# A change to a kernel

A Trainium2 kernel in raw Bass. Each change is traced through the code before it is run; then its result is given, and at the end why.

## The inputs

From the reference program:

~~~python
kernel_name = 'mk_xattn_ffn_d4_seqx_r8_77b4ba'
~~~

The reference program's inputs, by name, type and shape:

~~~text
x: float32 [16, 64, 512]
ctx_4096: float32 [16, 64, 512]
mask_1x1xSxS2_ff0: float32 [1, 1, 64, 64]
L0_xattn_Wq: float32 [64, 64]
L0_xattn_bq: float32 [64]
L0_xattn_Wk: float32 [64, 64]
L0_xattn_bk: float32 [64]
L0_xattn_Wv: float32 [64, 64]
L0_xattn_bv: float32 [64]
L0_xattn_Wo: float32 [64, 64]
L0_xattn_bo: float32 [64]
L0_ffn_A: float32 [8, 16, 512]
L0_ffn_B: float32 [8, 512, 16]
L0_ffn_Wr: float32 [8, 512]
L0_ffn_br: float32 [8]
L1_xattn_Wq: float32 [1536, 512]
L1_xattn_Wk: float32 [384, 512]
L1_xattn_Wv: float32 [384, 512]
L1_xattn_Wo: float32 [512, 1536]
L1_ffn_A: float32 [4, 16, 512]
L1_ffn_B: float32 [4, 512, 16]
L1_ffn_Wr: float32 [4, 512]
L2_xattn_q_proj_w: float32 [4096, 512]
L2_xattn_k_proj_w: float32 [1024, 512]
L2_xattn_v_proj_w: float32 [1024, 512]
L2_xattn_o_proj_w: float32 [512, 4096]
L2_xattn_q_norm_w: float32 [128]
L2_xattn_k_norm_w: float32 [128]
L2_ffn_W_base: float32 [512, 512]
L2_ffn_b_base: float32 [512]
L2_ffn_W_router: float32 [8, 512]
L2_ffn_b_router: float32 [8]
L2_ffn_lora_A: float32 [8, 512, 16]
L2_ffn_lora_B: float32 [8, 16, 512]
L3_xattn_Wq: float32 [512, 4096]
L3_xattn_Wk: float32 [512, 1024]
L3_xattn_Wv: float32 [512, 1024]
L3_xattn_Wo: float32 [4096, 512]
L3_xattn_q_norm_w: float32 [128]
L3_xattn_k_norm_w: float32 [128]
L3_ffn_weight_packed: int32 [4096, 32]
L3_ffn_weight_scales: float32 [4096]
L3_ffn_weight_zeros: float32 [4096]
L3_ffn_bias: float32 [512]
~~~

## The kernel

This version passes the check below. Parts that the changes do not touch are left out, as marked.

~~~python
from contextlib import ExitStack
import numpy as np
import concourse.bass as bass
from concourse import mybir
ALU = mybir.AluOpType
ACT = mybir.ActivationFunctionType
AX = mybir.AxisListType
F32 = mybir.dt.float32
F32R = mybir.dt.float32r
I32 = mybir.dt.int32
P = 128
D = 512
KD = D // P
B, S = 16, 64
T = B * S // P
HG = 4
NB = 2
W0 = 16
H0 = 8
PAD0 = W0 // 2
KW = D + W0
# ... lines 22 to 44 left out
def build(nc, a):
# ... lines 46 to 48 left out
    F0 = Experts(8, 16, False, 2, 0)
# ... lines 50 to 54 left out
    steps0 = [(p, w) for p in range(2) for w in range(W0)]
    direct = lambda p, w: w >= W0 - 2 or (p == 0 and w < 2)
# ... lines 57 to 69 left out
    with ExitStack() as ctx:
        used = nc.sbuf_usable_end - nc.sbuf_bytes_remaining
        def at(name, shape, dt, offset):
            n = int(np.prod(shape[1:])) * 4
            return nc.alloc_sbuf_tensor_at(name, shape, dt, offset=offset), offset + (n + 31) // 32 * 32
# ... lines 75 to 79 left out
        w_at = o
# ... lines 81 to 109 left out
        xn = [None, None]
        for s in range(2):
            xn[s], o = at(f"xn{s}", [P, D], F32, o)
        bias, o = at("bias_rows", [P, D], F32, o)
        bias_at = o
        o += 256
        work = o
        qkh = [None, None]; vh = [None] * 4; vl = [None] * 4
        sq, o = at("squares", [P, QC], F32, work)
# ... lines 119 to 123 left out
        qT, o = at("qT", [P, HG * P], F32, o)
        kT, o = at("kT", [P, 2 * P], F32, o)
# ... lines 126 to 136 left out
        assert o <= nc.sbuf_usable_end, o - nc.sbuf_usable_end
        lr, o = at("low_logits", [P, T, 136], F32, work)
        gated, o = at("gated", [P, T, P], F32, o)
        gT, o = at("gatedT", [P, T, P], F32, o)
        Bf, o = at("expert_out", [P, D], F32, o)
        z, o = at("z", [P, T, 8], F32, o)
        z2, o = at("z2", [P, T, 8], F32, o)
        z3, o = at("z3", [P, T, 8], F32, o)
        zr, o = at("zr", [P, T], F32, o)
        zs, o = at("zs", [P, T], F32, o)
        zt, o = at("zt", [P, T], F32, o)
        pair, o = at("pairs", [P, T, 8, 8], F32, o)
        pair2, o = at("pairs2", [P, T, 4, 4], F32, o)
        gates, o = at("gates", [P, T, 8], F32, o)
        assert o <= nc.sbuf_usable_end
        packed, o = at("packed", [P, 4, 256], I32, wo_at)
        low4, o = at("low4", [P, 4, 256], I32, o)
        wdq, o = at("w_dequant", [P, 4, 8, 32, 2], F32, o)
        assert o <= w_end
        wsc, o = at("w_scales", [P, 4, 8], F32, bias_at)
        wze, o = at("w_zeros", [P, 4, 8], F32, o)
        WQh[2], o = at("f0_hi", [P, KD, F0.cols], F32R, w_at)
        WQl[2], o = at("f0_lo", [P, KD, F0.cols], F32R, o)
        ctxn, _ = at("ctxn", [P, T, D], F32, o)
        o_bh, o = at("o_by_head", [P, HD, D], F32, o)
        assert o <= wo0_at
        ctxT, o = at("ctxT", [P, KD, B * S], F32, wo0_at)
        v0_at = o
        V0, o = at("v_padded", [P, T, KW], F32, o)
        o_l0, _ = at("o_l0", [P, T, D], F32, o)
        K0, o = at("k_padded", [P, T, KW], F32, o)
        E0, o = at("head_sum", [P, 2, 32], F32, o)
        w0, o = at("w_l0", [P, 4, P], F32, o)
        b0, o = at("b_l0", [P, 4], F32, o)
# ... lines 171 to 189 stand in the diff
            ps[name] = ctx.enter_context(nc.psum_tensor("ps_" + name, [P, 512], F32))
        sems = {}
        def sem(name):
            if name not in sems:
                sems[name] = ctx.enter_context(nc.semaphore(name))
            return sems[name]
        STEP = {
            "pe": ["kv_mm", "q_mm", "qkT_mm", "s_mm", "pT_mm", "av_mm", "y_mm"],
            "act": ["v_hi", "qT_ev", "exp", "pT_hi", "oT_hi", "squared"],
            "dve": ["v_lo", "hat", "hat_k", "kT_ev", "smax", "ssub", "ssum", "srec", "prob", "pT_lo", "oT_lo", "x_add", "sumsq", "meansq"],
            "pool": ["rnorm"],
        }
        block = ctx.enter_context(nc.Block())
        def prime(eng, who):
            for name in STEP[who]:
                eng.sem_inc(sem(name), START)
        def tile_of(H, k, t, s):
            return H[:, k, 2 * t:2 * t + 2, :, s].rearrange("p b j -> p (b j)")
        def row(t3, i):
            return t3[:, bass.ds(i, 1), :].rearrange("p a b -> p (a b)")
        def bh_rows(t):
            r = 32 * (t % 4) + 16 * (t // 4)
            return slice(r, r + 16)
        e_bank = lambda j: ps[("s", "pT", "oT")[j % 3]]
        out_bank = lambda t: ps[("s", "pT", "oT", "y")[t % 4]]
        def lr_bank(t, cols):
            return ps["kT"][:, 256 * t:256 * t + cols] if t < 2 else ps[("s", "pT")[t % 2]][:, 0:cols]
        def dense_bank(t):
            return ps["qT"] if t == 0 else ps[("y", "oT", "kT")[(t - 1) % 3]]
        def norm_bank(phase, t):
            if phase % 2:
                return ps[("q", "kv")[t % 2]]
            return ps[("s", "pT", "qT", "kT", "s", "pT", "s", "pT")[t]]
        @block.sync
        def _(sp):
            sp.dma_start(w0[:, :, :], a["w0"]).then_inc(sem("w0_in"), 16)
            sp.dma_start(b0[:, :], a["b0"]).then_inc(sem("b0_in"), 16)
            for h in range(T // 2):
                sp.dma_start(ctxn[:, 2 * h:2 * h + 2, :], a["ctx"][2 * h * P:2 * (h + 1) * P, :].rearrange("(t p) d -> p t d", p=P))\
                    .then_inc(sem(f"ctx_in{h}"), 16)
            sp.dma_start(E0[:, :, :], a["head_sum"]).then_inc(sem("e_in"), 16)
# ... lines 231 to 237 left out
            sp.dma_start(bias[:, :], a["f2_bias"].partition_broadcast(P)).then_inc(sem("small_in"), 16)
# ... lines 239 to 248 left out
            def load_group(l, g, name):
                for c in range(KD):
                    load(c, l.c0 + g * CHUNKS + c, a[name + "_qkv"][bass.ds(g, 1), c].rearrange("o p n -> (o p) n"))
                for c in range(2):
                    load(c, l.c0 + g * CHUNKS + KD + c,
                         a[name + "_o"][bass.ds(g, 1), :, c * STG:c * STG + l.o_cols(c)].rearrange("o p n -> (o p) n"))
            for c in range(2):
                load(c, F0.c0 + c, a["f0_ar"][c])
            sp.wait_ge(sem("pads"), 2)
            for t in range(T):
                sp.wait_ge(sem("v_ev"), t + 1)
                for k in range(4):
                    sp.dma_start(Vb[bh_rows(t), 2 * k:2 * k + 2, :], V0[32 * k:32 * k + 32, t, :]).then_inc(sem("vb_in"), 16)
            for c in range(2, KD):
                load(c, F0.c0 + c, a["f0_ar"][c])
# ... lines 264 to 273 left out
            for g in range(0, L1.groups):
                load_group(L1, g, "l1")
            load_experts(F1, a["f1_ar"])
            sp.wait_ge(sem("x_add"), L1.end)
            sp.dma_start(Bf[0:F1.er, :], a["f1_b"]).then_inc(sem("ff_in"), 16)
            for g in range(0, L2.groups):
                load_group(L2, g, "l2")
            load_experts(F2, a["f2_ar"])
            sp.wait_ge(sem("x_add"), L2.end)
            sp.dma_start(Bf[:, :], a["f2_b"]).then_inc(sem("ff_in"), 16)
            for g in range(0, L3.groups):
                load_group(L3, g, "l3")
            sp.wait_ge(sem("bias_add"), T)
            sp.dma_start(bias[:, :], a["f3_bias"].partition_broadcast(P)).then_inc(sem("bias_in"), 16)
            sp.wait_ge(sem("y_mm"), L3.end - T)
            sp.dma_start(packed[:, :, :], a["packed"].rearrange("(t p) c -> p t c", p=P)).then_inc(sem("pk_in"), 16)
            for t in range(T):
                sp.wait_ge(sem("dense_add"), T + t + 1)
                sp.dma_start(a["out"][t * P:(t + 1) * P, :], X[:, t, :]).then_inc(sem("out"), 16)
            sp.wait_ge(sem("out"), 16 * T)
# ... lines 294 to 300 stand in the diff
                    pe.matmul(out, sh, mh, start=(k == 0), stop=False)
                    pe.matmul(out, sh, ml, start=False, stop=False)
                    last = pe.matmul(out, sl, mh, start=False, stop=(k == n - 1))
                return last
            def norm_T(phase, t):
                pe.wait_ge(sem("ln_xn"), phase * T + t + 1)
                last_user = t - 2 if phase % 2 or t >= 6 else t - 4
                if last_user >= 0:
                    pe.wait_ge(sem("ln_lo"), (phase - 1) * T + last_user + 1)
                bank = norm_bank(phase, t)
                for k in range(KD):
                    last = pe.transpose(bank[:, k * P:(k + 1) * P], xn[t % 2][:, k * P:(k + 1) * P], ident[:, :])
# ... lines 313 to 349 stand in the diff
                    if direct(p, w):
                        pe.wait_ge(sem("pv"), j + 1)
                    else:
                        pe.wait_ge(sem("pair"), pair_no[j] + 1)
                    for d in range(4):
                        if j == W0:
                            pe.wait_ge(sem("acc_ev"), d + 1)
                        pe.matmul(ps_acc[:, d, :], ident[:, :], prod_of[j % RING][:, d, :], start=(w == 0),
                                  stop=(w == W0 - 1), skip_group_check=True).then_inc(sem("acc_mm"), 1)
                def weight_sum(w):
                    pe.wait_ge(sem("e_exp"), w + 1)
                    pe.matmul(ps["y"][:, :], ident[:, :], dots[:, w, :], start=(w == 0), stop=(w == W0 - 1),
                              skip_group_check=True).then_inc(sem("e_sum"), 1)
                def out(t):
                    pe.wait_ge(sem(f"o_in{t}"), 64)
                    if t >= 4:
                        pe.wait_ge(sem("x_l0"), t - 3)
                    pe.matmul(out_bank(t)[:, :], w0[:, 3, :], o_l0[:, t, :], start=True, stop=True).then_inc(sem("y_l0"), 1)
                pe.wait_ge(sem("small_in"), SMALL)
                pe.wait_ge(sem("e_cast"), 1)
                for j in added:
                    if j == W0:
                        for w in range(W0 // 2, W0):
                            weight_sum(w)
                    add_products(j)
                    if j < W0 and added.index(j) < W0 // 2:
# ... lines 376 to 381 left out
            def dequantised_T(k):
                pe.wait_ge(sem("wdq"), 2)
                bank = ps[("qT", "kT", "s", "pT")[k]]
                wk = wdq[:, :, :, :, :].rearrange("p t g j e -> p t (g j e)")
                for o_ in range(4):
                    last = pe.transpose(bank[:, o_ * P:(o_ + 1) * P], wk[:, o_, k * P:(k + 1) * P], ident[:, :])
                last.then_inc(sem("wdq_T"), 1)
            def experts(f, phase, index, x_done, part=None):
# ... lines 390 to 395 left out
                products = lambda t, c: [(tile_of(HTh, k, t, 1), tile_of(HTl, k, t, 1), wh[:, k, c], wl[:, k, c])
                                         for k in range(KD)]
                def low_rank(t):
                    if cols:
# ... lines 400 to 402 left out
                        passes(lr_bank(t, cols), products(t, slice(off, off + cols)))\
                            .then_inc(sem("lr_mm"), 1)
                def dense(t):
                    if off:
# ... lines 407 to 409 left out
                        elif t == 1:
                            pe.wait_ge(sem("x_add"), x_done)
                        elif t == 3 and f is not None:
                            pe.wait_ge(sem("lr_ev"), index * T + 2)
                        passes(dense_bank(t)[:, :], products(t, slice(0, D))).then_inc(sem("dense_mm"), 1)
                def gates_T(h):
                    pe.wait_ge(sem("gated"), 2 * index + h + 1)
                    for j in range(4):
                        last = pe.transpose(ps[("qT", "kT")[h]][0:f.er, j * P:j * P + P],
                                            gated[:, 4 * h + j, 0:f.er], ident[:, :])
                    last.then_inc(sem("gT_mm"), 1)
                def expand(t):
# ... lines 422 to 424 left out
                    pe.matmul(ps[("oT", "y", "q", "kv")[t % 4]][:, :], gT[0:f.er, t, :], Bf[0:f.er, :],
# ... lines 426 to 437 left out
                elif index == 0:
# ... lines 439 to 471 left out
            def attention(l, phase, fill):
                d, cols = l.d, l.cols
                def project(n, t, slot, g):
# ... lines 475 to 479 left out
                    for j in range(l.tiles):
# ... lines 481 to 484 left out
                        last = passes(ps["kv"][:, j * 2 * d:(j + 1) * 2 * d],
                                      [(st_(HTh, k), st_(HTl, k), WQh[slot][:, k, HG * d:cols],
                                        WQl[slot][:, k, HG * d:cols]) for k in range(KD)])
                    last.then_inc(sem("kv_mm"), 1)
# ... lines 489 to 493 left out
                def transpose_qk(n):
# ... lines 495 to 498 left out
                    for h in range(HG):
                        pe.transpose(ps["qT"][0:d, h * P:(h + 1) * P], hat[:, h * d:(h + 1) * d], ident[:, :])
                    for j in range(l.tiles):
                        last = pe.transpose(ps["kT"][0:d, j * P:(j + 1) * P],
                                            hat[:, (HG + j) * d:(HG + j + 1) * d], ident[:, :])
                    last.then_inc(sem("qkT_mm"), 1)
                def scores(n):
# ... lines 506 to 508 left out
                    for hp in range(2):
                        for b in range(NB):
                            c = (hp * NB + b) * l.keys
                            last = pe.matmul(ps["s"][:, c:c + l.keys], qT[0:d, (b * 2 + hp) * P:(b * 2 + hp + 1) * P],
                                             kT[0:d, b * l.keys:(b + 1) * l.keys], start=True, stop=True)
                    last.then_inc(sem("s_mm"), 1)
                def transpose_p(n):
                    pe.wait_ge(sem("prob"), n + 1)
                    pe.wait_ge(sem("pT_lo"), n)
                    if l.tiles == 2:
                        for b in range(NB):
                            for hp in range(2):
                                c = (hp * NB + b) * P
                                last = pe.transpose(ps["pT"][:, (b * 2 + hp) * P:(b * 2 + hp + 1) * P],
                                                    sc[:, c:c + P], ident[:, :])
                    else:
                        for hp in range(2):
                            last = pe.transpose(ps["pT"][:, hp * P:(hp + 1) * P], sc[:, hp * P:(hp + 1) * P],
                                                ident[:, :])
                    last.then_inc(sem("pT_mm"), 1)
                def values(n, v):
# ... lines 530 to 532 left out
                    if l.tiles == 2:
                        for b in range(NB):
                            c = slice(b * 2 * P, (b + 1) * 2 * P)
                            last = passes(ps["oT"][0:d, c], [(vh[v][:, b * d:(b + 1) * d], vl[v][:, b * d:(b + 1) * d],
                                                              pTh[:, c], pTl[:, c])])
                    else:
                        last = passes(ps["oT"][0:d, :], [(vh[v][:, 0:d], vl[v][:, 0:d], pTh[:, :], pTl[:, :])])
                    last.then_inc(sem("av_mm"), 1)
# ... lines 541 to 566 left out
                for i in range(0, l.groups // 2):
                    for s in range(2 * T):
# ... lines 569 to 582 left out
                        if s < 2 * T - 2:
                            full_step()
                            continue
# ... lines 586 to 610 left out
            experts(F0, 1, 0, 0)
# ... lines 612 to 620 left out
        def _(act):
            prime(act, "act")
            act.sem_inc(sem("dots_ev"), 2)
# ... lines 624 to 634 left out
            def cut_experts(f, only=None):
                n = f.cols + (D if f.dense else 0)
                for c in range(KD) if only is None else (only,):
                    cut_hi(c, f.c0 + c, WQh[f.slot][:, c, 0:n], P, n)
            def cut_chunk(l, c, slot, g=None):
                k = l.c0 + c + (0 if g is None else g * CHUNKS)
                if c < KD:
                    cut_hi(c, k, WQh[slot][:, c, 0:l.cols], P, l.cols)
                else:
                    n = l.o_cols(c - KD)
                    cut_hi(c, k, WOh[slot][:, 2 * (c - KD):2 * (c - KD) + n // D, :].rearrange("p h n -> p (h n)"),
                           P, n)
            def norm_x(phase, t):
                act.wait_ge(sem("ln_shift"), 2 * phase + t // 4 + 1)
                if t >= 2:
                    act.wait_ge(sem("ln_T"), (phase - 1) * T + t - 1)
                act.activation(xn[t % 2][:, :], X[:, t, :], ACT.Identity, bias=shift[:, t:t + 1],
                               scale=rstd[:, t:t + 1]).then_inc(sem("ln_xn"), 1)
            def norm_hi(phase, t):
                act.wait_ge(sem("ln_T"), (phase - 1) * T + t + 1)
                copy(HTh[:, :, 2 * t:2 * t + 2, :, 1], norm_bank(phase, t)[:, :].rearrange("p (k b j) -> p k b j", k=KD, b=NB))\
# ... lines 656 to 672 stand in the diff
                def first_weights(w):
                    if w < 6:
                        act.wait_ge(sem("e_sub"), w // 2 + 1)
                    else:
                        act.wait_ge(sem("e_sub_pool"), w - 5)
                    if w >= 3:
                        act.wait_ge(sem("pv"), w - 2)
                    exp_of(w, e_bank(w)[:, :]).then_inc(sem("e_ps"), 1)
                    exp_of(w, dots[:, w, :]).then_inc(sem("e_exp"), 1)
                def second_weights(w):
                    act.wait_ge(sem("e_exp"), w + 1)
                    act.wait_ge(sem("pv"), W0 + w - 2)
                    copy(e_bank(W0 + w)[:, :], dots[:, w, :]).then_inc(sem("e_ps"), 1)
                def acc_out(d):
                    act.wait_ge(sem("acc_mm"), 4 * (added.index(W0) - 1) + d + 1)
                    copy(o_bh[:, d, :], ps_acc[:, d, :]).then_inc(sem("acc_ev"), 1)
                for w in range(W0):
                    dots_out(w)
                    if w == 2:
                        act.wait_ge(sem("small_in"), SMALL)
                        copy(ident_r[:, :], ident[:, :]).then_inc(sem("e_cast"), 1)
                    if 4 <= w < 4 + KD:
                        cut_experts(F0, w - 4)
                for w in range(W0):
                    first_weights(w)
                for w in range(W0):
# ... lines 699 to 705 left out
            def experts(f, phase, cuts):
# ... lines 707 to 715 left out
                def gates_T(h):
                    act.wait_ge(sem("gT_mm"), 2 * index + h + 1)
                    copy(gT[0:f.er, 4 * h:4 * h + 4, :].rearrange("p t n -> p (t n)"),
                         ps[("qT", "kT")[h]][0:f.er, :]).then_inc(sem("gT_ev"), 1)
# ... lines 720 to 750 left out
            def dequantised_hi(k):
                act.wait_ge(sem("wdq_T"), k + 1)
                copy(WQh[1][:, k, 0:D], ps[("qT", "kT", "s", "pT")[k]][:, :]).then_inc(sem("wdq_hi"), 1)
            def attention(l, f, phase):
                d = l.d
                def v_and_squares(n, v):
                    act.wait_ge(sem("kv_mm"), n + 1)
                    act.wait_ge(sem("av_mm"), n - 3)
                    kv = ps["kv"][:, 0:l.tiles * 2 * d].rearrange("p (j c) -> p j c", j=l.tiles)
                    if l.norm_eps is not None:
                        act.wait_ge(sem("sumsq"), n - NORM0)
                        act.activation(sq[:, HG * d:(HG + l.tiles) * d].rearrange("p (j c) -> p j c", j=l.tiles),
                                       kv[:, :, 0:d], ACT.Square)
                    copy(vh[v][:, 0:l.tiles * d].rearrange("p (j c) -> p j c", j=l.tiles), kv[:, :, d:2 * d])\
# ... lines 765 to 768 left out
                def qT_out(n):
                    act.wait_ge(sem("qkT_mm"), n + 1)
                    act.wait_ge(sem("s_mm"), n)
                    copy(qT[0:d, :].rearrange("p (b h q) -> p h b q", b=NB, h=HG),
                         ps["qT"][0:d, :].rearrange("p (h b q) -> p h b q", h=HG, b=NB)).then_inc(sem("qT_ev"), 1)
# ... lines 774 to 777 left out
                def pT_out(n):
                    act.wait_ge(sem("pT_mm"), n + 1)
                    act.wait_ge(sem("av_mm"), n)
                    if l.tiles == 2:
                        copy(pTh[:, :], ps["pT"][:, :]).then_inc(sem("pT_hi"), 1)
                    else:
                        for b in range(NB):
                            last = copy(pTh[b * S:(b + 1) * S, b * 2 * P:(b + 1) * 2 * P],
                                        block_of(b))
                        last.then_inc(sem("pT_hi"), 1)
                def block_of(b):
                    return ps["pT"][b * S:(b + 1) * S, 0:2 * P]
                by_head = lambda v: v[0:d, :].rearrange("p (h b q) -> p b h q", h=HG, b=NB)
                from_batch = lambda v: v[0:d, :].rearrange("p (b h q) -> p b h q", b=NB, h=HG)
                def oT_out(n):
                    act.wait_ge(sem("av_mm"), n + 1)
                    act.wait_ge(sem("y_mm"), n)
                    if not l.packed:
                        copy(by_head(oTh), from_batch(ps["oT"])).then_inc(sem("oT_hi"), 1)
                        return
                    copy(by_head(oTh)[:, :, 0:3], from_batch(ps["oT"])[:, :, 0:3])
                    for c in range(3):
                        last = copy(oTh[d:P, c * P:(c + 1) * P].rearrange("p (b q) -> p b q", b=NB), tail_of(c))
                    last.then_inc(sem("oT_hi"), 1)
                def tail_of(c):
                    return ps["oT"][c * 32:(c + 1) * 32, :].rearrange("p (b h q) -> p h b q", b=NB, h=HG)[:, 3]
# ... lines 804 to 815 left out
                for i in range(0, l.groups // 2):
                    for s in range(2 * T):
# ... lines 818 to 840 left out
                        if 0 <= c < CHUNKS:
# ... lines 842 to 845 left out
                            else:
# ... lines 847 to 849 left out
                                if c < KD and f is not None:
                                    if i > last_i - 1:
                                        act.wait_ge(sem("y_mm"), n - 1)
                                        cut_experts(f, c)
# ... lines 854 to 885 left out
            experts(F0, 1, cuts)
# ... lines 887 to 900 left out
        def _(pool):
# ... lines 902 to 912 left out
            def cut_experts(f, chunks=range(KD)):
                n = f.cols + (D if f.dense else 0)
                for c in chunks:
                    cut_lo(c, f.c0 + c, WQl[f.slot][:, c, 0:n], WQh[f.slot][:, c, 0:n], P, n)
# ... lines 917 to 925 left out
            def norm_rstd(phase, h):
                tt = slice(4 * h, 4 * h + 4)
                pool.wait_ge(sem("ln_mv"), phase * T + 4 * h + 4)
                if phase:
                    pool.wait_ge(sem("ln_xn"), (phase - 1) * T + 4 * h + 4)
                pool.tensor_scalar(ve[:, tt], mv[:, tt, 1], LNEPS, None, ALU.add).then_inc(sem("ln_ve"), 1)
                pool.tensor_scalar(mneg[:, tt], mv[:, tt, 0], -1.0, None, ALU.mult).then_inc(sem("ln_ve"), 1)
                pool.wait_ge(sem("ln_ve"), 4 * phase + 2 * h + 2)
                pool.tensor_tensor(rstd[:, tt], ve[:, tt], mhalf[:, 0:4], ALU.pow).then_inc(sem("ln_rstd"), 1)
                pool.wait_ge(sem("ln_rstd"), 2 * phase + h + 1)
                pool.tensor_tensor(shift[:, tt], mneg[:, tt], rstd[:, tt], ALU.mult).then_inc(sem("ln_shift"), 1)
            def attention(l, f, phase):
# ... lines 938 to 948 left out
                for i in range(0, l.groups // 2):
                    for s in range(2 * T):
# ... lines 951 to 956 left out
                                norms(n + 2)
                        c = s % T - 1
                        if 0 <= c < CHUNKS:
                            slot = slots[(s // T + 1) % 2]
                            if s < T:
                                cut_chunk(l, c, slot, i * 2 + 1)
                            else:
                                if i < last_i:
                                    cut_chunk(l, c, slot, i * 2 + 2)
                                if c < KD and f is not None:
                                    if i > last_i - 1:
                                        cut_experts(f, (c,))
                        if s == 2 * T - 4:
                            if i > last_i - 1:
                                norm_rstd(phase + 1, 0)
                norm_rstd(phase + 1, 1)
            def add_bias(phase, tiles):
                for t in tiles:
                    pool.wait_ge(sem("ln_xn"), phase * T + t + 1)
# ... lines 976 to 982 stand in the diff
            def pair_sum(j):
                pool.wait_ge(sem("pv"), j + 2)
                even, odd = prod_of[j % RING], prod_of[j % RING + 1]
                pool.tensor_tensor(even[:, :, :], even[:, :, :], odd[:, :, :], ALU.add).then_inc(sem("pair"), 1)
            def over_sum(k):
                pool.wait_ge(sem("acc_ev"), 2 * k + 2)
                pool.wait_ge(sem("rec"), 1)
                oo = o_bh[:, 2 * k:2 * k + 2, :]
                pool.tensor_tensor(oo, oo, rec[:, :].unsqueeze(1).to_broadcast([P, 2, D]), ALU.mult).then_inc(sem("o_first"), 1)
            for j in pair_no:
                if j == W0 + 10:
                    over_sum(0)
                    over_sum(1)
                pair_sum(j)
            norm_rstd(1, 0)
            norm_rstd(1, 1)
            def cut_ctx(c):
                pool.wait_ge(sem("ctx_hi"), c + 1)
                sub(HTl[:, c, :, :, 0], ctxT[:, c, :].rearrange("p (b j) -> p b j", b=B),
# ... lines 1002 to 1031 left out
        def _(dve):
# ... lines 1033 to 1050 left out
            def windowed_attention():
                for pad in (K0, V0):
                    dve.memset(pad[:, :, 0:PAD0], 0.0)
                    dve.memset(pad[:, :, PAD0 + D:KW], 0.0).then_inc(sem("pads"), 1)
                dve.memset(mx0[:, :], -3.0e38).then_inc(sem("max_l0"), 1)
                dve.wait_ge(sem("b0_in"), 16)
                def v_out(t):
                    dve.wait_ge(sem("l0_mm"), 2 * t + 2)
                    dve.tensor_scalar(V0[:, t, PAD0:PAD0 + D], ps[("q", "kv", "s", "qT", "kT", "pT")[(2 * t + 1) % 6]][:, :],
                                      b0[:, 2:3], None, ALU.add).then_inc(sem("v_ev"), 1)
                def norm_x(t):
                    dve.wait_ge(sem("ln_shift"), t // 4 + 1)
                    if t >= 2:
                        dve.wait_ge(sem("l0_mm"), 2 * T + t - 1)
                    dve.tensor_scalar(xn[t % 2][:, :], X[:, t, :], mv[:, t, 0:1], rstd[:, t:t + 1],
                                      ALU.subtract, ALU.mult).then_inc(sem("ln_xn"), 1)
                for t in range(T):
                    if t < 4:
                        v_out(t)
                    dve.wait_ge(sem(f"x_in{t // 2}"), 16)
                    stats(t)
                    if t == 3:
                        mean_var(0, 0)
                    elif t == 5:
                        v_out(4)
                        v_out(5)
                        norm_x(0)
                        norm_x(1)
                    elif t == 7:
                        mean_var(0, 1)
                        v_out(6)
                        v_out(7)
# ... lines 1083 to 1111 stand in the diff
                        mx0[:, :].unsqueeze(1).to_broadcast([P, 2, D])).then_inc(sem("e_sub"), 1)
                def weighted(j):
                    p, w = steps0[j]
                    dve.wait_ge(sem("e_ps"), j + 1)
                    if j >= RING:
                        name, count = released[j - RING]
                        dve.wait_ge(sem(name), count)
                    dve.tensor_tensor(prod_of[j % RING][:, :, :], e_bank(j)[:, :].unsqueeze(1).to_broadcast([P, 4, D]),
                                      Vb[:, 4 * p:4 * p + 4, w:w + D], ALU.mult).then_inc(sem("pv"), 1)
                def over_sum(k):
                    dve.wait_ge(sem("acc_mm"), 4 * (len(added) - 1) + 2 * k + 2)
                    dve.tensor_tensor(o_bh[:, 4 + 2 * k:6 + 2 * k, :], ps_acc[:, 2 * k:2 * k + 2, :],
                                      rec[:, :].unsqueeze(1).to_broadcast([P, 2, D]), ALU.mult).then_inc(sem("o_last"), 1)
                def x_update(t):
                    dve.wait_ge(sem("y_l0"), t + 1)
                    dve.scalar_tensor_tensor(X[:, t, :], out_bank(t)[:, :], b0[:, 3:4], X[:, t, :], ALU.add, ALU.add)\
                        .then_inc(sem("x_l0"), 1)
                def stats_l0(t):
                    dve.wait_ge(sem("x_l0"), t + 1)
                    stats(t)
                dve.wait_ge(sem("vb_in"), 16 * 4 * T)
                for j in range(2 * W0):
                    weighted(j)
                    if j == W0 + 6:
                        dve.wait_ge(sem("e_sum"), W0)
# ... lines 1137 to 1149 left out
            def gating(f, index, h, meanwhile=lambda: None):
                e = f.e
                tt = slice(4 * h, 4 * h + 4)
# ... lines 1153 to 1155 left out
                logits = lr[:, tt, f.er:f.er + e]
                over_e = lambda v: v[:, tt].unsqueeze(2).to_broadcast([P, 4, e])
                zv, ev, wv, gv = z[:, tt, 0:e], z2[:, tt, 0:e], z3[:, tt, 0:e], gates[:, tt, 0:e]
                pv, qv = pair[:, tt, 0:e, 0:e], pair2[:, tt, :, :]
                r1, s1, t1 = zr[:, tt], zs[:, tt], zt[:, tt]
                as_j = lambda v: v.unsqueeze(2).to_broadcast([P, 4, e, e])
                as_e = lambda v: v.unsqueeze(3).to_broadcast([P, 4, e, e])
                if index != 1:
                    link(dve.tensor_tensor(zv, logits, rb[index // 2][:, 0:e].unsqueeze(1).to_broadcast([P, 4, e]), ALU.add))
                if index == 0:
# ... lines 1166 to 1169 left out
                    link(dve.tensor_reduce(s1, ev, AX.X, ALU.add))
                    link(dve.reciprocal(t1, s1))
                    link(dve.scalar_tensor_tensor(gv, ev, e * 32.0 / 16.0, over_e(zt), ALU.mult, ALU.mult))
                elif index == 1:
# ... lines 1174 to 1177 left out
                    link(dve.tensor_tensor(qv, qv,
                                           tri[:, :].rearrange("p (a b) -> p a b", a=e).unsqueeze(1).to_broadcast([P, 4, e, e]),
                                           ALU.mult))
                    link(dve.tensor_tensor(pv, pv, qv, ALU.add))
                    link(dve.tensor_reduce(wv, pv, AX.X, ALU.add))
                    meanwhile()
                    dve.wait_ge(sem("gate_exp"), 2 + h + 1)
                    link(dve.scalar_tensor_tensor(ev, wv, 1.5, ev, ALU.is_lt, ALU.mult))
                    link(dve.tensor_reduce(s1, ev, AX.X, ALU.add))
                    link(dve.reciprocal(t1, s1))
                    link(dve.scalar_tensor_tensor(gv, ev, 4.0, over_e(zt), ALU.mult, ALU.mult))
                else:
# ... lines 1190 to 1192 left out
                    link(dve.tensor_reduce(wv, pv, AX.X, ALU.add))
                    link(dve.tensor_scalar(wv, wv, 1.0, None, ALU.is_lt))
                    dve.tensor_reduce(r1, wv, AX.X, ALU.add)
                    link(dve.tensor_tensor(ev, wv, zv, ALU.mult))
                    link(dve.tensor_reduce(s1, ev, AX.X, ALU.add))
                    link(dve.reciprocal(t1, r1))
                    link(dve.scalar_tensor_tensor(s1, s1, -1.0, t1, ALU.add, ALU.mult))
                    link(dve.tensor_tensor(ev, zv, over_e(zs), ALU.subtract))
                    link(dve.tensor_scalar(gv, ev, 0.0, None, ALU.max))
                dve.tensor_tensor(gated[:, tt, 0:f.er].rearrange("p t (e r) -> p t e r", e=e),
                                  lr[:, tt, 0:f.er].rearrange("p t (e r) -> p t e r", e=e),
                                  gv.unsqueeze(3).to_broadcast([P, 4, e, f.r]), ALU.mult).then_inc(sem("gated"), 1)
            def dense_add(n_dense, tiles):
                for t in tiles:
                    dve.wait_ge(sem("dense_mm"), n_dense + t + 1)
                    dve.wait_ge(sem("bias_add"), n_dense + t + 1)
                    dve.tensor_tensor(X[:, t, :], X[:, t, :], dense_bank(t)[:, :], ALU.add)\
                        .then_inc(sem("dense_add"), 1)
            def experts(f, phase):
                index = (phase - 1) // 2
                dense = (lambda *tiles: dense_add(0, tiles)) if f.dense else (lambda *tiles: None)
                def x_update(t):
                    dve.wait_ge(sem("ff_mm"), index * T + t + 1)
                    dve.tensor_tensor(X[:, t, :], X[:, t, :], ps[("oT", "y", "q", "kv")[t % 4]][:, :], ALU.add)\
# ... lines 1217 to 1256 left out
            def attention(l, norm_w, phase, dequantise=None):
                d, keys = l.d, l.keys
                nq = HG + l.tiles
                def v_rest(n, v):
                    dve.wait_ge(sem("v_hi"), n + 1)
                    kv = ps["kv"][:, 0:l.tiles * 2 * d].rearrange("p (j c) -> p j c", j=l.tiles)
                    sub(vl[v][:, 0:l.tiles * d].rearrange("p (j c) -> p j c", j=l.tiles), kv[:, :, d:2 * d],
                        vh[v][:, 0:l.tiles * d].rearrange("p (j c) -> p j c", j=l.tiles).bitcast(F32))\
                        .then_inc(sem("v_lo"), 1)
                def sum_squares(n):
# ... lines 1267 to 1270 left out
                    dve.tensor_reduce(ss[:, 0:nq], sq[:, 0:nq * d].rearrange("p (h c) -> p h c", h=nq), AX.X, ALU.add)\
# ... lines 1272 to 1274 left out
                    dve.tensor_scalar(ms[:, 0:nq], ss[:, 0:nq], 1.0 / d, l.norm_eps, ALU.mult, ALU.add)\
                        .then_inc(sem("meansq"), 1)
                def hats(n, p):
# ... lines 1278 to 1280 left out
                    kv = ps["kv"][:, 0:l.tiles * 2 * d].rearrange("p (j c) -> p j c", j=l.tiles)[:, :, 0:d]
                    k_out = qkh[p][:, HG * d:nq * d].rearrange("p (j c) -> p j c", j=l.tiles)
                    if l.norm_eps is None:
                        dve.tensor_copy(k_out, kv).then_inc(sem("hat_k"), 1)
                        dve.tensor_copy(qkh[p][:, 0:HG * d], ps["q"][:, 0:HG * d]).then_inc(sem("hat"), 1)
                    else:
                        dve.wait_ge(sem("rnorm"), n - NORM0 + 1)
                        dve.tensor_tensor(k_out, kv, rs[:, HG:nq].unsqueeze(2).to_broadcast([P, l.tiles, d]), ALU.mult)\
                            .then_inc(sem("hat_k"), 1)
                        dve.tensor_tensor(qkh[p][:, 0:HG * d].rearrange("p (h c) -> p h c", h=HG),
                                          ps["q"][:, 0:HG * d].rearrange("p (h c) -> p h c", h=HG),
                                          rs[:, 0:HG].unsqueeze(2).to_broadcast([P, HG, d]), ALU.mult)\
                            .then_inc(sem("hat"), 1)
                def kT_out(n):
                    dve.wait_ge(sem("qkT_mm"), n + 1)
                    dve.wait_ge(sem("s_mm"), n)
                    src = ps["kT"][0:d, 0:l.tiles * P]
                    if norm_w is None:
                        dve.tensor_copy(kT[0:d, 0:l.tiles * P], src).then_inc(sem("kT_ev"), 1)
                    else:
                        dve.tensor_scalar(kT[0:d, 0:l.tiles * P], src, norm_w, None, ALU.mult).then_inc(sem("kT_ev"), 1)
# ... lines 1302 to 1304 left out
                def score_rest(n):
                    dve.wait_ge(sem("s_mm"), n + 1)
                    dve.wait_ge(sem("pT_mm"), n)
                    if l.masked:
                        dve.scalar_tensor_tensor(s3, p3, l.scale, mask[:, :].unsqueeze(1).to_broadcast([P, 4, keys]),
                                                 ALU.mult, ALU.add).then_inc(sem("masked"), 1)
# ... lines 1311 to 1317 left out
                def probs(n):
                    dve.wait_ge(sem("exp"), n + 1)
                    dve.tensor_reduce(ssum[:, :], s3, AX.X, ALU.add).then_inc(sem("ssum"), 1)
# ... lines 1321 to 1323 left out
                    dve.tensor_tensor(s3, s3, over_k(srec), ALU.mult).then_inc(sem("prob"), 1)
                def pT_rest(n):
                    dve.wait_ge(sem("pT_hi"), n + 1)
                    if l.tiles == 2:
                        sub(pTl[:, :], ps["pT"][:, :], pTh[:, :].bitcast(F32)).then_inc(sem("pT_lo"), 1)
                    else:
                        for b in range(NB):
                            c = slice(b * 2 * P, (b + 1) * 2 * P)
                            r = slice(b * S, (b + 1) * S)
                            last = sub(pTl[r, c], ps["pT"][r, 0:2 * P], pTh[r, c].bitcast(F32))
                        last.then_inc(sem("pT_lo"), 1)
                by_head = lambda v: v[0:d, :].rearrange("p (h b q) -> p b h q", h=HG, b=NB)
                from_batch = lambda v: v[0:d, :].rearrange("p (b h q) -> p b h q", b=NB, h=HG)
                def oT_rest(n):
                    dve.wait_ge(sem("oT_hi"), n + 1)
                    if not l.packed:
                        sub(by_head(oTl), from_batch(ps["oT"]), by_head(oTh).bitcast(F32)).then_inc(sem("oT_lo"), 1)
                        return
                    sub(by_head(oTl)[:, :, 0:3], from_batch(ps["oT"])[:, :, 0:3], by_head(oTh)[:, :, 0:3].bitcast(F32))
                    for c in range(3):
                        out, hi = [v[d:P, c * P:(c + 1) * P].rearrange("p (b q) -> p b q", b=NB) for v in (oTl, oTh)]
                        last = sub(out, tail_of(c), hi.bitcast(F32))
                    last.then_inc(sem("oT_lo"), 1)
                def tail_of(c):
                    return ps["oT"][c * 32:(c + 1) * 32, :].rearrange("p (b h q) -> p h b q", b=NB, h=HG)[:, 3]
                def x_update(n, t):
                    dve.wait_ge(sem("y_mm"), n + 1)
                    dve.tensor_tensor(X[:, t, :], X[:, t, :], ps["y"][:, :], ALU.add).then_inc(sem("x_add"), 1)
# ... lines 1352 to 1368 left out
                for i in range(0, l.groups // 2):
                    for s in range(2 * T):
# ... lines 1371 to 1392 left out
                        if s < 2 * T - 2:
# ... lines 1394 to 1402 left out
                            continue
# ... lines 1404 to 1425 left out
            def dequantised_lo(k):
                dve.wait_ge(sem("wdq_hi"), k + 1)
                sub(WQl[1][:, k, 0:D], ps[("qT", "kT", "s", "pT")[k]][:, :], WQh[1][:, k, 0:D].bitcast(F32))\
                    .then_inc(sem("wdq_lo"), 1)
            def dequantise(step):
# ... lines 1431 to 1434 left out
                elif step == 1:
                    dve.tensor_scalar(packed[:, :, :], packed[:, :, :], 4, 15, ALU.logical_shift_right, ALU.bitwise_and)\
                        .then_inc(sem("nibbles"), 1)
                elif step < 4:
                    nib = (low4, packed)[step - 2]
                    dve.wait_ge(sem("nibbles"), step - 1)
                    dve.tensor_tensor(wdq[:, :, :, :, step - 2], nib[:, :, :].rearrange("p t (g c) -> p t g c", g=8),
                                      wsc[:, :, :].unsqueeze(3).to_broadcast(shape), ALU.mult).then_inc(sem("wdq_mul"), 1)
                else:
                    dve.wait_ge(sem("wdq_mul"), step - 3)
                    w = wdq[:, :, :, :, step - 4]
                    dve.tensor_tensor(w, w, wze[:, :, :].unsqueeze(3).to_broadcast(shape), ALU.add).then_inc(sem("wdq"), 1)
# ... lines 1447 to 1449 left out
            experts(F0, 1)
            attention(L1, None, 2)
            experts(F1, 3)
            for j in range(2):
                dve.tensor_tensor(kw[:, j:j + 1], knorm[:, 2 * j:2 * j + 1], knorm[:, 2 * j + 1:2 * j + 2], ALU.mult)\
# ... lines 1455 to 1466 left out
def kernel(**inputs):
# ... lines 1468 to 1496 left out
    w0 = {n: pair_rows(v["L0_xattn_W" + n]) for n in "qkvo"}
    b0 = {n: np.tile(v["L0_xattn_b" + n], 2) for n in "qkvo"}
    w0["v"], b0["v"], w0["o"] = w0["v"][:, by_head], b0["v"][by_head], w0["o"][by_head]
    arrays = {
# ... lines 1501 to 1506 left out
        "head_sum": head,
        "w0": np.ascontiguousarray(np.stack([w0[n] for n in "qkvo"], 1)),
        "b0": np.ascontiguousarray(np.stack([b0[n] for n in "qkvo"], 1)),
# ... lines 1510 to 1542 left out
~~~

## The check

Each version is built for the chip and then run in the instruction-level simulator with its race detector on. The run must end, and the outputs must be finite and agree with the reference within bounds. A version can fail by a data race, a semaphore race, a deadlock, NaN or inf, wrong values, a read of memory that it has not written, or a refusal by the build. The simulator fills memory that was never written with NaN and refuses most reads of bytes that still belong to an earlier tile.

## Change 1, to the kernel above

~~~diff
--- before.py
+++ after.py
@@ -171,19 +171,26 @@
         assert o <= w_end
         dots, o = at("dots", [P, W0, D], F32, HT_at)
         Vb, o = at("v_by_head", [P, HD, KW], F32, o)
-        pairs_at = [o, o + 4 * 2 * D]
-        assert o + 2 * 4 * 2 * D <= w_at
-        q0, o = at("q_l0", [P, T, D], F32, work)
-        pairs_at += [o, o + 4 * 2 * D]
-        mx0, o = at("max_l0", [P, D], F32, o + 2 * 4 * 2 * D)
+        ht_rest = o
+        qk_v = [None] * 4; qk_p = [None, None]
+        for s in (1, 3):
+            qk_v[s], o = at(f"prods{s}", [P, 3, D], F32, o)
+        assert o <= w_at
+        q0, o = at("q_l0", [P, 3, D], F32, work)
+        qk_p[0], o = at("prods_of_first0", [P, 3, D], F32, o)
+        for s in (0, 2):
+            qk_v[s], o = at(f"prods{s}", [P, 2, D], F32, o)
+        qk_p[1], _ = at("prods_of_first1", [P, 3, D], F32, v0_at)
+        slot_bytes = 4 * 4 * D
+        assert o <= work + 3 * slot_bytes
+        mx0, o = at("max_l0", [P, D], F32, work + 3 * slot_bytes)
         rec, o = at("rec_l0", [P, D], F32, o)
         assert o <= nc.sbuf_usable_end
-        pair_of = [at(f"prods{s}", [P, 2, D], F32, pairs_at[s])[0] for s in range(4)]
-        qk_prod = [pair_of[t // 2][:, t % 2, :] for t in range(T)]
-        slot_bytes = 4 * 4 * D
-        prod_at = (work, work + slot_bytes, pairs_at[0], pairs_at[2], v0_at, v0_at + slot_bytes)
+        prod_at = (work, work + slot_bytes, work + 2 * slot_bytes, ht_rest, v0_at, v0_at + slot_bytes)
         prod_of = [at(f"pv_prod{s}", [P, 4, D], F32, prod_at[s])[0] for s in range(RING)]
         with nc.psum_tensor("ps_acc", [P, 4, 512], F32) as ps_acc:
+            pass
+        with nc.psum_tensor("ps_q_l0", [P, 5, 512], F32) as ps_q_l0:
             pass
         ps = {}
         for name in ("q", "kv", "qT", "kT", "s", "pT", "oT", "y"):
@@ -294,7 +301,6 @@
         @block.tensor
         def _(pe):
             prime(pe, "pe")
-            pe.sem_inc(sem("sum_mm"), 4)
             def passes(out, groups):
                 n = len(groups)
                 for k, (sh, sl, mh, ml) in enumerate(groups):
@@ -313,37 +319,44 @@
                 last.then_inc(sem("ln_T"), 1)
             def windowed_attention():
                 banks = ("q", "kv", "s", "qT", "kT", "pT")
+                def evicted(m):
+                    pe.wait_ge(sem("v_ev" if m % 2 else "l0_ev"), m // 2 + 1)
                 pe.wait_ge(sem("w0_in"), 16)
-                for m in range(3 * T):
-                    t = m // 2 if m < 2 * T else m - 2 * T
+                for m in range(2 * T):
+                    t = m // 2
                     if m >= 6:
-                        if m % 2 == 0 or m - 6 >= 2 * T:
-                            pe.wait_ge(sem("l0_ev"), (m - 6) // 2 + 1 if m - 6 < 2 * T else m - 5 - T)
-                        else:
-                            pe.wait_ge(sem("v_ev"), (m - 6) // 2 + 1)
-                    if m < 2 * T:
-                        if m % 4 == 0:
-                            pe.wait_ge(sem(f"ctx_in{t // 2}"), 16)
-                        j, moving = 1 + m % 2, ctxn[:, t, :]
+                        evicted(m - 6)
+                    if m % 4 == 0:
+                        pe.wait_ge(sem(f"ctx_in{t // 2}"), 16)
+                    pe.matmul(ps[banks[m % 6]][:, :], w0[:, 1 + m % 2, :], ctxn[:, t, :], start=True, stop=True)\
+                        .then_inc(sem("l0_mm"), 1)
+                for t in range(T):
+                    pe.wait_ge(sem("ln_xn"), t + 1)
+                    if t >= 2:
+                        evicted((11, 12, 13, 15, 10, 14)[t - 2])
+                    out_q = ps[("y", "oT", "pT")[t]][:, :] if t < 3 else ps_q_l0[:, t - 3, :]
+                    pe.matmul(out_q, w0[:, 0, :], xn[t % 2][:, :], start=True, stop=True).then_inc(sem("l0_mm"), 1)
+                def head_sums(w):
+                    bank = ps[("y", "oT")[w % 2]]
+                    if w < 2:
+                        pe.wait_ge(sem("l0_ev"), T + w + 1)
                     else:
-                        pe.wait_ge(sem("ln_xn"), t + 1)
-                        j, moving = 0, xn[t % 2][:, :]
-                    pe.matmul(ps[banks[m % 6]][:, :], w0[:, j, :], moving, start=True, stop=True).then_inc(sem("l0_mm"), 1)
-                def head_sums(w, h, m):
-                    pe.wait_ge(sem("prod"), w * (T // 2) + (m + 1))
-                    if m == 0:
-                        pe.wait_ge(sem("dots_ev"), w + 1)
-                    for e in range(2):
-                        t = 2 * m + e
+                        pe.wait_ge(sem("max_l0"), w)
+                    def head_sum(t, moving, first):
                         c = 32 * (t % 4)
-                        last = pe.matmul(ps[("y", "oT")[h]][c:c + 32, :], E0[:, t // 4, :], qk_prod[t],
-                                         start=(t < 4), stop=(t >= 4))
+                        return pe.matmul(bank[c:c + 32, :], E0[:, t // 4, :], moving, start=first, stop=not first)
+                    for k in range(2):
+                        pe.wait_ge(sem("prod_v"), 2 * w + k + 1)
+                        for e in range(2 + k):
+                            last = head_sum(3 + 2 * k + e, qk_v[(2 * w + k) % 4][:, e, :], 2 * k + e < 4)
+                        last.then_inc(sem("sum_mm"), 1)
+                    pe.wait_ge(sem("prod_p"), w + 1)
+                    for t in range(3):
+                        last = head_sum(t, qk_p[w % 2][:, t, :], False)
                     last.then_inc(sem("sum_mm"), 1)
                 pe.wait_ge(sem("e_in"), 16)
-                for i in range(0, W0 // 2):
-                    for h in range(2):
-                        for m in range(T // 2):
-                            head_sums(i * 2 + h, h, m)
+                for w in range(W0):
+                    head_sums(w)
                 pe.wait_ge(sem("dots_ev"), W0 + 2)
                 def add_products(j):
                     p, w = steps0[j]
@@ -656,17 +669,16 @@
                     .then_inc(sem("ln_hi"), 1)
             def windowed_attention():
                 act.wait_ge(sem("b0_in"), 16)
-                for m in range(3 * T):
-                    t = m // 2 if m < 2 * T else m - 2 * T
-                    j = 1 + m % 2 if m < 2 * T else 0
-                    if j == 2:
-                        continue
-                    dst = (q0[:, t, :], K0[:, t, PAD0:PAD0 + D])[j]
-                    act.wait_ge(sem("l0_mm"), m + 1)
-                    act.activation(dst, ps[("q", "kv", "s", "qT", "kT", "pT")[m % 6]][:, :], ACT.Identity, bias=b0[:, j:j + 1])\
+                for t in range(T):
+                    act.wait_ge(sem("l0_mm"), 2 * t + 1)
+                    act.activation(K0[:, t, PAD0:PAD0 + D], ps[("q", "s", "kT")[t % 3]][:, :], ACT.Identity,
+                                   bias=b0[:, 1:2]).then_inc(sem("l0_ev"), 1)
+                for t in range(3):
+                    act.wait_ge(sem("l0_mm"), 2 * T + t + 1)
+                    act.activation(q0[:, t, :], ps[("y", "oT", "pT")[t]][:, :], ACT.Identity, bias=b0[:, 0:1])\
                         .then_inc(sem("l0_ev"), 1)
                 def dots_out(w):
-                    act.wait_ge(sem("sum_mm"), w * (T // 2) + (T // 2 + 4))
+                    act.wait_ge(sem("sum_mm"), 3 * w + 3)
                     copy(dots[:, w, :], ps[("y", "oT")[w % 2]][:, :]).then_inc(sem("dots_ev"), 1)
                 def exp_of(w, out):
                     return act.activation(out, dots[:, w, :], ACT.Exp, scale=float(HD) ** -0.5)
@@ -976,7 +988,14 @@
                     pool.tensor_tensor(X[:, t, :], X[:, t, :], bias[:, :], ALU.add).then_inc(sem("bias_add"), 1)
             norm_rstd(0, 0)
             norm_rstd(0, 1)
-            cut_experts(F0)
+            pool.wait_ge(sem("l0_ev"), T + 3)
+            pool.wait_ge(sem("pads"), 2)
+            for w in range(W0):
+                if w >= 2:
+                    pool.wait_ge(sem("sum_mm"), 3 * (w - 2) + 3)
+                pool.tensor_tensor(qk_p[w % 2][:, :, :], q0[:, :, :], K0[:, 0:3, w:w + D], ALU.mult).then_inc(sem("prod_p"), 1)
+                if w >= W0 - KD - 2 and w < W0 - 2:
+                    cut_experts(F0, (w - W0 + KD + 2,))
             pool.wait_ge(sem("max_l0"), W0 + 1)
             for w in range(6, W0):
                 sub(dots[:, w, :], dots[:, w, :], mx0[:, :]).then_inc(sem("e_sub_pool"), 1)
@@ -1083,29 +1102,26 @@
                 for t in range(2, T):
                     norm_x(t)
                 dve.wait_ge(sem("pads"), 2)
-                dve.wait_ge(sem("l0_ev"), 2 * T)
+                dve.wait_ge(sem("l0_ev"), T)
                 def running_max(w):
                     dve.wait_ge(sem("dots_ev"), w + 3)
                     dve.wait_ge(sem("max_l0"), w + 1)
-                    dve.tensor_tensor(mx0[:, :], mx0[:, :], dots[:, w, :], ALU.max).then_inc(sem("max_l0"), 1)
-                def products(w, m):
-                    dve.wait_ge(sem("sum_mm"), w * (T // 2) + (m + 1))
-                    tt = slice(2 * m, 2 * m + 2)
-                    dve.tensor_tensor(pair_of[m][:, :, :], q0[:, tt, :], K0[:, tt, bass.ds(w, D)],
-                                      ALU.mult).then_inc(sem("prod"), 1)
-                for w in range(2):
-                    for m in range(T // 2):
-                        products(w, m)
-                for i in range(1, W0 // 2):
-                    for h in range(2):
-                        for m in range(T // 2):
-                            products(i * 2 + h, m)
-                            if m == 0:
-                                running_max(i * 2 + (h - 2))
+                    dve.tensor_tensor(mx0[:, :], mx0[:, :], ps[("y", "oT")[w % 2]][:, :], ALU.max).then_inc(sem("max_l0"), 1)
+                def products(w, k):
+                    tt = slice(3 + 2 * k, 5 + 3 * k)
+                    if w == 0:
+                        dve.wait_ge(sem("l0_mm"), 2 * T + 5 + 3 * k)
+                    elif w >= 2:
+                        dve.wait_ge(sem("sum_mm"), 3 * (w - 2) + k + 1)
+                    dve.scalar_tensor_tensor(qk_v[(2 * w + k) % 4][:, :, :], ps_q_l0[:, 2 * k:2 * k + 2 + k, :], b0[:, 0:1],
+                                             K0[:, tt, w:w + D], ALU.add, ALU.mult).then_inc(sem("prod_v"), 1)
+                for w in range(W0):
+                    for k in range(2):
+                        products(w, k)
+                        if w >= 2 and k == 0:
+                            running_max(w - 2)
                 running_max(W0 - 2)
-                dve.wait_ge(sem("dots_ev"), W0 + 2)
-                dve.wait_ge(sem("max_l0"), W0)
-                dve.tensor_tensor(mx0[:, :], mx0[:, :], dots[:, W0 - 1, :], ALU.max).then_inc(sem("max_l0"), 1)
+                running_max(W0 - 1)
                 dve.wait_ge(sem("max_l0"), W0 + 1)
                 for w in range(0, 6, 2):
                     sub(dots[:, w:w + 2, :], dots[:, w:w + 2, :],
~~~

### Trace

1. Hunks in order.
- SBUF layout: `qk_v[1]`, `qk_v[3]` after `Vb`; `q0` shrinks to 3 tiles; `qk_p[0]`, `qk_v[0]`, `qk_v[2]` in `work`; `qk_p[1]` at `v0_at`; `prod_at` reordered; PSUM alias `ps_q_l0` of 5 banks.
- PE start: the `sum_mm` preload of 4 goes.
- PE windowed attention: k/v projections, then q projections into y, oT, pT and `ps_q_l0`; `head_sums(w)` on y/oT, three `sum_mm` increments per w.
- ACT: K evictions, three q evictions, new `dots_out` count.
- Pool: products of tiles 0 to 2 (`prod_p`), with `cut_experts(F0, ...)` spread into that loop.
- DVE: products of tiles 3 to 7 from PSUM (`prod_v`); `running_max` reads PSUM.

2. Space. In `work`: q0 is 3·512·4 = 6144 B, qk_p[0] 6144, qk_v[0] and qk_v[2] 4096 each, 20480 in all, under 3·8192 = 24576. `mx0` stays at work+24576, where it was before (16384+8192). After `dots` (32768) and `Vb` (8·528·4 = 16896) come 12288 B more, 61952 in all. The indices of HTh and HTl suggest 4·1024·2·4 = 32768 B each, 65536 together, leaving 3584 B if those two fill the region. Their allocation is left out; on that reading the assert holds.

3. PSUM alias. `ps_q_l0` opens and closes empty as `ps_acc` does, so it covers the first five names: q, kv, qT, kT, s. Projection m uses `banks[m % 6]`, so the last users are m=10 kT, 11 pT, 12 q, 13 kv, 14 s, 15 qT. The q projection t=2 goes to pT and waits on 11; t=3 to q, on 12; t=4 to kv, on 13; t=5 to qT, on 15; t=6 to kT, on 10; t=7 to s, on 14. The tuple `(11, 12, 13, 15, 10, 14)` matches each one.

4. Could the projection phase deadlock? The q matmul at t=5 waits `v_ev >= 8`. DVE runs `v_out(6)` and `v_out(7)` before `norm_x(2)`, and these need `l0_mm` 14 and 16, which precede any q matmul. `norm_x(t)` waits `2 * T + t - 1`, that is q matmul t-2. No cycle. The ACT bank list `("q", "s", "kT")[t % 3]` equals `banks[2t % 6]`.

5. Head sums. Order for one w: tiles 3, 4 (quadrants 96, 0), then 5, 6, 7 (32, 64, 96), then Pool's 0, 1, 2 (0, 32, 64). `first` is 2k+e<4: true for 3, 4, 5, 6 and false for 7. Each quadrant thus gets one start followed by one accumulating matmul. The Trainium skill's PSUM page says the start clears bits per bank and written quadrant, so the four groups in one bank do not disturb each other.

6. Product slots. `(2 * w + k) % 4` gives 0, 1 for even w and 2, 3 for odd; k=0 needs 2 tiles, k=1 needs 3, as allocated. The DVE slice `2 * k:2 * k + 2 + k` gives 0:2 and 2:5, and tt gives 3:5 and 5:8. At w=0 the waits are `l0_mm` 21 and 24, the projections of tiles 4 and 7. At w=2 the waits are `sum_mm` 1 and 2; at w=15 they are 40 and 41, which release w=13. One PSUM tensor input with an SBUF second input and a `[P, 1]` scalar is legal.

7. Bank reuse of y/oT. Head sum w=2 waits `max_l0 >= 2`: memset gives 1, `running_max(0)` gives 2. `running_max(0)` waits `dots_ev >= 3`, which is the preload 2 plus ACT's copy of w=0. Both readers are therefore finished and do not overlap. For w=0 and w=1, `l0_ev` 9 and 10 cover the q evictions from y and oT. At w=15, `max_l0 >= 15` follows `running_max(13)`. ACT's `3 * w + 3` equals 48 at w=15, the full count.

8. Pool loop. w=0 writes `qk_p[0]` in `work`; w=1 writes `qk_p[1]`; from w=2 the wait is `sum_mm >= 3 * (w - 2) + 3`. `l0_ev >= T + 3` covers q0 and all of K0's centre, and `pads >= 2` covers the padding. cut_experts runs at w=10 to 13 for chunks 0 to 3, after ACT's cuts at `dots_out` 4 to 7. The waits inside `cut_lo` are left out.

9. Is the memory of `qk_p[1]` free at w=1? `qk_p[1], _ = at("prods_of_first1", [P, 3, D], F32, v0_at)` and `V0, o = at("v_padded", [P, T, KW], F32, o)` share the base, since `v0_at = o` stands just before the latter. The product covers 6144 B; a V0 tile is 528·4 = 2112 B, so tiles 0, 1 and most of 2 are overwritten.

10. Who reads V0? SP issues, after `sp.wait_ge(sem("v_ev"), t + 1)`, `sp.dma_start(Vb[...], V0[32 * k:32 * k + 32, t, :]).then_inc(sem("vb_in"), 16)`. The read is known to be finished through `vb_in`. The Trainium skill's DMA page states that the full completion count is what shows a DMA's data has landed; issue by SP shows nothing.

11. Does Pool reach w=1 only after `vb_in`? Between start and w=1 the printed Pool waits are `ln_mv`, its own `ln_ve` and `ln_rstd`, `l0_ev >= 11` and `pads >= 2`. `l0_ev` 11 comes from ACT after `l0_mm >= 19`; PE's t=2 matmul waits `v_ev >= 6` and `ln_xn >= 3`. These order V0's DVE writes of tiles 0 to 2 before the Pool write, but not SP's DMA reads of them. The printed paths in PE, ACT and DVE before this point hold no `vb_in` wait; DVE's `dve.wait_ge(sem("vb_in"), 16 * 4 * T)` comes after the running maxima.

12. Could a left-out line near the start of the Pool block supply the wait? A full `vb_in` wait there would precede `norm_rstd(0, 0)`. But `vb_in` in full needs `v_out(6)`, which DVE issues after `norm_x(0)`, which needs `ln_shift` from that same `norm_rstd`. That would be a cycle, so no full wait can stand there. The lines from `norm_rstd(0, 0)` to the product loop are all printed.

13. Did the earlier layout protect this address? Yes: its first new user was `prod_of[4]`, written by DVE `weighted(4)` after the `vb_in` wait. The new Pool write comes much earlier, without it.

14. Remaining places. `prod_at` swaps slots 2 and 3. Slots 0 to 2 overlay q0, qk_p[0], qk_v[0] and qk_v[2]; `weighted` follows `e_ps`, which follows the running maximum of w=15 and hence all head sums. That is ordered. `sum_mm`, `prod_v` and `prod_p` each have one incrementing engine and fixed counts.

15. Weighing. Layout, bank tuple, accumulation flags and counts hold on the printed lines. The Pool write of w=1 into V0's bytes has no ordering against the DMA reads that build `Vb`, whatever the timing. If the write came first, `Vb` would take products in place of values, but the race detector should meet the unordered pair first. The forecast is a data race at `v0_at`.

Verdict before the run: it fails with a data race (chance of passing: 6 in 100).

### Result

The version failed with a data race.

~~~text
RaceCondition: Single-core race (core 0)
WRITE(prods_of_first1_141) without proper synchronization with prior op READ(v_padded_127) that updates vb_in to 16, but this WRITE only waited on vb_in >= 0. The prior op is SDMA packets on HWDGE queue of SP (qSPDynamicHW) engines 0,1,2,3,4,5,6,7,8,9,10,11,12,13,14,15 (#19 on engine 0).
Prior Instruction I-174 :  SP DMACopy wait:S[v_ev]>=1 out=[dt.float32@v_by_head_134_set:[[4224, 16], [528, 2], [1, 528]]] in=[dt.float32@v_padded_127_set:[[4224, 32], [1, 1], [1, 528]]] queue=qSPDynamicHW mode=Copy oob_is_err=True cce_op=AluOpType.bypass single_packet=False ant_dge_precooked=False  update:S[vb_in]+=16
Current Instruction I-18229 :  PL TensorTensor out=[dt.float32@prods_of_first1_141_set:[[1536, 128], [1, 1536]]] in=[dt.float32@q_l0_137_set:[[1536, 128], [1, 1536]], dt.float32@k_padded_129_set+1:[[4224, 128], [528, 3], [1, 512]]] op=AluOpType.mult  update:S[prod_p]++1
~~~

## Trying a fix

Steps 9 to 11 found this fault: `prods_of_first1` is `qk_p[1]`, `v_padded` is `V0`, and `prod_p` marks Pool's product of w=1, which waited on `vb_in` >= 0. A repair must make Pool wait for all 512 of `vb_in` before that write.

~~~diff
--- before.py
+++ after.py
@@ -994,4 +994,6 @@
                 if w >= 2:
                     pool.wait_ge(sem("sum_mm"), 3 * (w - 2) + 3)
+                elif w == 1:
+                    pool.wait_ge(sem("vb_in"), 16 * 4 * T)
                 pool.tensor_tensor(qk_p[w % 2][:, :, :], q0[:, :, :], K0[:, 0:3, w:w + D], ALU.mult).then_inc(sem("prod_p"), 1)
                 if w >= W0 - KD - 2 and w < W0 - 2:
~~~

The 32 DMAs add 16 each, so 512 means every read of `V0` has finished before Pool writes at w=1. The new risk is a cycle. SP's printed work before these reads needs `pads`, `v_ev` and two F0 loads; DVE gives `v_ev` 8 before `norm_x(2)`, without `prod_p`. The left-out waits inside `load` likely do not need a later Pool cut. A second fault hidden behind the first, in the spread cuts for instance, remains possible. Chance of passing: 85 in 100.

The patched version passed the check.

The run confirms that the added wait closes the race and brings no deadlock in the simulator; the patched version was not run on a chip. It cures the fault. "must make Pool wait for all 512" is too strong: a separate semaphore for the reads of tiles 0 to 2 would also do. The full wait gives up the overlap of Pool's products from w=1 with the later reads. The forecast guessed at the waits inside `load`.

## Why change 1 failed

The deciding rule comes from the Trainium skill's DMA page: the full completion count is what shows that a DMA's data has landed, and its reads are then finished too. Before the change, the first reuse of `v0_at` was `prod_of[4]`, which DVE writes after its own full wait. A chip has no other ordering here, so a late read could put products into `Vb` (not run).

The trace in hindsight. Steps 9 to 11 decided it, and they hold. The recounts agree: 61952 B, `l0_mm` 21 and 24, `sum_mm` 40 and 41, 11 for `l0_ev`. Step 2 inferred the region's size from the indices of HTh and HTl, because the lines that allocate them are left out. Steps 11 and 12 worked around left-out lines at the start of the Pool block; step 12 excluded only a full wait there, and the message closes the rest. The patched version keeps the layout and the other changes, and its run named no second fault.

To carry over. When a scratch buffer is laid over bytes that a DMA still reads, check that the new writer's wait chain reaches that DMA's full completion count. A semaphore showing that the source was written does not show that it has been read.
